# A change to a kernel

A Trainium2 kernel in raw Bass for eight cores. Each change is traced through the code before it is run; then its result is given, and at the end why.

## The inputs

From the reference program:

~~~python
kernel_name = 'mk_xattn_ffn_d2_seqx_r4_8a31a8'
~~~

The reference program's inputs, by name, type and shape, before any split over the cores:

~~~text
x: float32 [16, 256, 256]
ctx_768: float32 [16, 256, 192]
mask_BxS_bk0: bool [16, 256]
L0_xattn_q_w: float32 [256, 256]
L0_xattn_q_b: float32 [256]
L0_xattn_kv_w: float32 [192, 512]
L0_xattn_kv_b: float32 [512]
L0_xattn_proj_w: float32 [256, 256]
L0_xattn_proj_b: float32 [256]
L0_ffn_w_gate: float32 [704, 256]
L0_ffn_w_up: float32 [704, 256]
L0_ffn_w_down: float32 [256, 704]
L1_xattn_Wq: float32 [256, 256]
L1_xattn_Wkv: float32 [512, 192]
L1_ffn_ternary_weight: int32 [256, 256]
L1_ffn_bias: float32 [256]
L1_ffn_act_scale: float32 []
~~~

## The kernel

This version passes the check below. Parts that the changes do not touch are left out, as marked.

~~~python
from contextlib import ExitStack
import concourse.bass as bass
from concourse import mybir
F32 = mybir.dt.float32
F16 = mybir.dt.float16
I32 = mybir.dt.int32
U8 = mybir.dt.uint8
ALU = mybir.AluOpType
ACT = mybir.ActivationFunctionType
AX_X = mybir.AxisListType.X
CORES = 8
P = 128
BATCH, N, C = 16, 256, 256
B = BATCH // CORES
CC = 192
H, D = 16, 16
I = 704
BLK = 16
T = N // P
KC = C // P
CK = CC // 2
IC = 6
# ... lines 23 to 30 stand in the diff
EPS = 1e-5
# ... lines 32 to 40 stand in the diff
    rep = lambda a: a.unsqueeze(2).to_broadcast([P, n, BLK])
    need(step(vec.tensor_reduce(amax, wide(src), AX_X, ALU.max, apply_absolute_value=True)))
    need(step(vec.tensor_scalar(scale, amax, 1.0 / 6.0, 1e-12, ALU.mult, ALU.max)))
    s_inv = step(vec.reciprocal(inv, scale))
    s_scaled = step(vec.tensor_scalar(scaled, scale, gain, None, ALU.mult))
    need(s_inv)
    s_xn = step(vec.tensor_tensor(wide(f0), wide(src), rep(inv), ALU.mult))
    need(s_scaled)
# ... lines 49 to 55 left out
    need(s_sh)
    step(vec.tensor_tensor(sl16, scaled, sh, ALU.subtract))
    s_sh16 = step(vec.tensor_copy(sh16, sh))
    need(s_t)
    s_sum = step(vec.scalar_tensor_tensor(f0, f0, 1.0 - 2.0 ** -22, f1, ALU.mult, ALU.add))
    need(s_sum)
    s_grid = step(vec.tensor_tensor(r16, f0, f1, ALU.subtract))
    need(s_grid)
# ... lines 64 to 71 stand in the diff
        sems = {}
        def sem(name):
            if name not in sems:
                sems[name] = ctx.enter_context(nc.semaphore(name))
            return sems[name]
        def sb(name, shape, dt=F32):
            return ctx.enter_context(nc.sbuf_tensor(name, shape, dt))
        def per_batch(name, shape, dt=F32):
            return [sb(f"{name}{b}", shape, dt) for b in batches]
        banks = ctx.enter_context(nc.psum_tensor("banks", [P, 8, 512], F32))
        bank = lambda n: banks[:, n, :]
# ... lines 83 to 87 left out
        w_kv0 = sb("w_kv0", [P, 2, 2 * C])
# ... lines 89 to 96 left out
        qb = sb("qb", [P, 2])
# ... lines 98 to 113 left out
        ctxT = per_batch("ctxT", [CK + 1, 2, N])
        m_in = per_batch("m_in", [P, T], U8)
        m_f = per_batch("m_f", [P, T])
        y = per_batch("y", [P, T, C])
        stats = {s: per_batch(f"stats_{s}", [P, T, 6]) for s in "PFQL"}
        mean_var = {s: per_batch(f"mean_var_{s}", [P, T, 2]) for s in "PFQL"}
        var_eps = {s: per_batch(f"var_eps_{s}", [P, T]) for s in "PFQL"}
        rstd = {s: per_batch(f"rstd_{s}", [P, T]) for s in "PFQL"}
# ... lines 122 to 134 stand in the diff
        x3b = per_batch("x3b", [P, T, C])
        f_grid = sb("f_grid", [P, T * C], F16)
        f_lo = per_batch("f_scale_lo", [P, 96], F16)
        f_q = per_batch("f_q", [P, 2, T, C], F16)
        f_qT = per_batch("f_qT", [P, 2, KC, N], F16)
# ... lines 140 to 144 left out
        l_x = [f_q[b][:, 0, :, :] for b in batches]
        l_xT = [f_qT[b][:, 0, :, :] for b in batches]
        fills = []
# ... lines 148 to 154 stand in the diff
                pe.wait_ge(sem(f"bank_read{at(name) % SHARED}"), at(name) // SHARED)
        def filled(ins, name):
            ins.then_inc(sem(f"bank_filled{at(name) % SHARED}"), 1)
        def wait_filled(eng, name):
            eng.wait_ge(sem(f"bank_filled{at(name) % SHARED}"), at(name) // SHARED + 1)
        def read(ins, name):
            ins.then_inc(sem(f"bank_read{at(name) % SHARED}"), 1)
        def wait_read(eng, name):
            eng.wait_ge(sem(f"bank_read{at(name) % SHARED}"), at(name) // SHARED + 1)
        rounds = [(l, b) for l in (0, 1) for b in batches]
        round_of = lambda l, b: rounds.index((l, b))
        halves_of = lambda name, rows=P: bank_of(name)[0:rows, :].rearrange("p (c n) -> p c n", c=2)
        block = ctx.enter_context(nc.Block())
        @block.tensor
        def _(pe):
            def transpose32(name, src):
                take_bank(pe, name)
                for c in range(KC):
                    for t in range(T):
                        last = nc.tensor.transpose(bank_of(name)[:, c * N + t * P:c * N + (t + 1) * P],
                                                   src[:, t, c * P:(c + 1) * P], ident[:, :])
                filled(last, name)
            def transpose16(name, srcs, rows=P):
                take_bank(pe, name)
                t16 = bank_of(name).bitcast(F16)
                for n, s in enumerate(srcs):
                    last = nc.tensor.transpose(t16[0:rows, n * P:(n + 1) * P], s, ident16[:, :])
                filled(last, name)
            def features(name, w, xT, rows):
                take_bank(pe, name)
                for m in range(2):
                    for c in range(2):
                        last = nc.tensor.matmul(bank_of(name)[:, m * N:(m + 1) * N],
# ... lines 188 to 190 left out
            def tokens(name, xT, w, rows, col):
                take_bank(pe, name)
                for t in range(T):
                    for c in range(2):
                        last = nc.tensor.matmul(bank_of(name)[:, t * C:(t + 1) * C],
                                                xT[0:rows[c], c, t * P:(t + 1) * P], w[0:rows[c], c, col:col + C],
                                                start=(c == 0), stop=(c == 1))
                filled(last, name)
            def product(dst, a, b, chunks):
                terms = [(p_a, p_b, c) for c in chunks for p_a, p_b in ((0, 0), (1, 0), (0, 1))]
                for n, (p_a, p_b, c) in enumerate(terms):
                    last = nc.tensor.matmul(dst, a(p_a, c), b(p_b, c), start=(n == 0), stop=(n == len(terms) - 1))
                return last
            def weight_t(n, p, k):
                pe.wait_ge(sem(("w_hi_ready", "w_lo_ready")[p]), n + 1)
                at_ = lambda c: (c * KC + k) * P if n < 2 else (k * IC + c) * P
                transpose16(f"W{n}{p}{k}", [w_parts[n % 2][:, p, at_(c):at_(c) + P] for c in range(IC)])
            def weight(n):
# ... lines 209 to 262 stand in the diff
                for t in range(T):
                    name = f"O{l}{b}{t}"
                    take_bank(pe, name)
                    for g in range(4):
                        last = nc.tensor.transpose(bank_of(name)[:, g * P:(g + 1) * P],
                                                   oT[:, g, t * P:(t + 1) * P], ident[:, :])
                    filled(last, name)
# ... lines 270 to 295 left out
            def down(t, b):
                name = f"DN{t}{b}"
                for p in range(2):
                    wait_read(pe, f"H{t}{p}{b}")
# ... lines 300 to 313 left out
            def linear(b):
# ... lines 315 to 317 left out
                take_bank(pe, name)
                for t in range(T):
                    for c in range(KC):
                        last = nc.tensor.matmul(bank_of(name)[:, t * C:(t + 1) * C],
# ... lines 322 to 333 stand in the diff
            for b in batches:
                pe.wait_ge(sem(f"loaded_ctx{b}"), 16)
                features(f"k0{b}", w_kv0, ctxT[b], (CK + 1, CK))
                pe.wait_ge(sem("loaded_q0"), 16)
                pe.wait_ge(sem(f"P_y{b}"), T)
# ... lines 339 to 372 stand in the diff
            gate_or_up("U", 0, 0, 0)
            o_rows(0, 1)
            weight_t(2, 1, 0)
            gate_or_up("G", 0, 1, 0)
            weight_t(2, 1, 1)
            gate_or_up("U", 0, 1, 0)
            project(1)
            tokens("v11", ctxT[1], w_kv1, (CK, CK), C)
# ... lines 381 to 391 left out
            query1_features(0)
            down(0, 1)
# ... lines 394 to 422 stand in the diff
        @block.sync
# ... lines 424 to 447 stand in the diff
                             ).then_inc(sem("out_stored"), 16)
            whole = I // P * P
            for b in batches:
                load(f"ctx{b}", ctxT[b][0:CK, :, :], ctx_t[b].rearrange("(c k) n -> k c n", k=CK))
                if b == 0:
                    load("kv0", w_kv0[0:CK, :, :], kv_w.rearrange("(c p) n -> p c n", p=CK))
                    load("kv0", w_kv0[CK:CK + 1, 0, :], kv_b.unsqueeze(0))
                load(f"x{b}", xr[b][:, :, :], x[b].rearrange("(t p) c -> p t c", p=P))
            load("q0", w_q0[:, :, :], q_w.rearrange("(c p) n -> p c n", p=P))
            with nc.allow_non_contiguous_dma(reason="256 biases, once"):
                load("qb", qb[:, :], q_b.rearrange("(c p) -> p c", p=P))
            sp.wait_ge(sem("pad_zeroed"), 2)
            load("gate", nat["gate"][:, 0:IC - 1, :], w_gate[0:whole, :].rearrange("(c p) n -> p c n", p=P))
# ... lines 461 to 486 stand in the diff
        @block.scalar
        def _(act):
            def load(name, dst, src):
                act.dma_start(dst, src).then_inc(sem(f"loaded_{name}"), 16)
            def copy(name, dst, src):
                wait_filled(act, name)
                read(nc.scalar.activation(dst, src, ACT.Copy), name)
            def parts_hi(w, l, b):
                name = f"{w}{l}{b}"
# ... lines 496 to 510 stand in the diff
                wait_filled(act, name)
                nc.scalar.activation(v_aug[l][b][:, :, :, 0:D],
                                     bank_of(name).rearrange("p (t h d) -> p t h d", t=T, h=H), ACT.Copy
                                     ).then_inc(sem(f"v_ready{l}{b}"), 1)
                act.wait_ge(sem(f"v_ready{l}{b}"), 1)
                act.sem_inc(sem(f"bank_read{at(name) % SHARED}"), 1)
            def weight_part(n, p, k):
                name = f"W{n}{p}{k}"
                t16 = bank_of(name).bitcast(F16)
                if n < 2:
                    copy(name, w_gu[:, p, k, n * I:(n + 1) * I], t16[:, 0:I])
                else:
                    copy(name, w_dn[:, p, :, k * P:(k + 1) * P],
                         t16[:, 0:IP].rearrange("p (c m) -> p c m", c=IC))
            def weight(n):
# ... lines 526 to 540 stand in the diff
                    wait_filled(act, "O{}{}{}".format(*rounds[r - 1], T - 1))
                act.wait_ge(sem("pv_done"), 4 * r + 2 * half + 2)
                nc.scalar.activation(oT[:, 2 * half:2 * half + 2, :],
                                     bank(O_BANK).rearrange("p (g n) -> p g n", g=2), ACT.Copy
                                     ).then_inc(sem("o_bank_read"), 1)
            def copy_max(l, b, f):
                copy(f"M{l}{b}{f}", m_T[l][b][:, f, :], bank_of(f"M{l}{b}{f}").bitcast(F16)[0:H, 0:N])
# ... lines 548 to 562 left out
            def quantized(b):
                copy(f"FT{b}", f_qT[b][:, :, :, :].rearrange("p a c n -> p (a c n)"), bank_of(f"FT{b}").bitcast(F16))
            def bring_table(func):
                nc.scalar.activation(rstd["P"][0][:, :], rstd["P"][1][:, :], func)
            def integers(b):
                copy(f"XI{b}", l_xT[b][:, :, :].rearrange("p c n -> p (c n)"),
                     bank_of(f"XI{b}").bitcast(F16)[:, 0:KC * N])
            for b in batches:
# ... lines 571 to 578 stand in the diff
            load("q1", w_q1[:, :, :], wq1_t.rearrange("(c p) n -> p c n", p=P))
            load("t", nat_t[:, :, :], wt_t.rearrange("(c p) n -> p c n", p=P))
            load("b1", b1[:, :], bias1.partition_broadcast(P))
            load("asc", asc[:, :], act_scale.partition_broadcast(P))
            with nc.allow_non_contiguous_dma(reason="256 bytes a sequence"):
                for b in batches:
# ... lines 585 to 612 stand in the diff
                weight_part(2, c, 1)
            transposed("OX1", 1)
            values_in(1, 1)
# ... lines 616 to 629 left out
            hidden(1, 1)
# ... lines 631 to 654 stand in the diff
            def inverse_deviation(s, b):
                pool.wait_ge(sem(f"{s}_ve{b}"), 1)
                nc.gpsimd.tensor_tensor(rstd[s][b][:, :], var_eps[s][b][:, :], minus_half[:, :], ALU.pow
                                        ).then_inc(sem(f"{s}_rstd{b}"), 1)
            def lo_product(lo, grid, scale, n):
                wide = lambda a: a.rearrange("p (b k) -> p b k", k=BLK)
                return nc.gpsimd.tensor_tensor(wide(lo), wide(grid),
                                               scale[:, 0:n].unsqueeze(2).to_broadcast([P, n, BLK]), ALU.mult)
            def weight(n, name, meanwhile=lambda: None):
                b3 = lambda a: a.rearrange("p (b k) -> p b k", k=BLK)
                src = nat[name][:, :, :].rearrange("p c n -> p (c n)")
                pool.wait_ge(sem("w_inv_ready"), n + 1)
                nc.gpsimd.tensor_tensor(b3(wf0[:, :]), b3(src), w_inv[n][:, :].unsqueeze(2).to_broadcast(
                    [P, IC * C // BLK, BLK]), ALU.mult).then_inc(sem("w_xn_ready"), 1)
                if n == 0:
                    pool.wait_ge(sem("w_xn_ready"), 1)
                    nc.gpsimd.memset(nat["down"][:, :, I:IP], 0.0).then_inc(sem("down_padded"), 1)
                meanwhile()
                pool.wait_ge(sem("w_step_ready"), n + 1)
                nc.gpsimd.tensor_tensor(wf0[:, :], wf0[:, :], wf1[:, :], ALU.add).then_inc(sem("w_rounded"), 1)
                pool.wait_ge(sem("w_rounded"), n + 1)
                nc.gpsimd.tensor_tensor(w_grid[n % 2][:, :], wf0[:, :], wf1[:, :], ALU.subtract
                                        ).then_inc(sem("w_grid_ready"), 1)
# ... lines 678 to 692 left out
            def biased(b):
                pool.wait_ge(sem("loaded_pb"), 16)
                pool.wait_ge(sem(f"P_y{b}"), T)
                for t in range(T):
                    ins = nc.gpsimd.tensor_tensor(xr[b][:, t, :], xr[b][:, t, :], pb[:, :], ALU.add)
                ins.then_inc(sem(f"xb_ready{b}"), 1)
            def add_bias(b):
                pool.wait_ge(sem("loaded_b1"), 16)
                pool.wait_ge(sem(f"x3_ready{b}"), T)
                for t in range(T):
                    ins = nc.gpsimd.tensor_tensor(x3b[b][:, t, :], xr[b][:, t, :], b1[:, :], ALU.add)
                ins.then_inc(sem(f"x3b_ready{b}"), 1)
# ... lines 705 to 711 left out
                                        ).then_inc(sem("ident_ready"), 1)
# ... lines 713 to 722 stand in the diff
            pool.wait_ge(sem("v_aug_zeroed"), 2 * B)
            for l in (0, 1):
                for b in batches:
                    nc.gpsimd.memset(v_aug[l][b][:, :, :, D:D + 1], 1.0).then_inc(sem("v_aug_ones"), 1)
            weight(0, "gate")
            weight_products(0)
            weight(1, "up", lambda: [biased(b) for b in batches])
# ... lines 730 to 748 left out
        def _(dve):
            chain = [0]
            def step(ins):
                chain[0] += 1
                ins.then_inc(sem("dve_chain"), 1)
                return chain[0]
            def need(n):
                dve.wait_ge(sem("dve_chain"), n)
            def normalize(s, src, b, factor=None, meanwhile=lambda: None):
# ... lines 758 to 760 left out
                for t in range(T):
                    need(aggr[t])
                    last = step(nc.vector.bn_aggr(mean_var[s][b][:, t, :], stats[s][b][:, t, :]))
# ... lines 764 to 769 left out
                if factor is not None:
                    last = step(nc.vector.tensor_tensor(rstd_f[s][b][:, :], r[:, :], factor, ALU.mult))
                    r = rstd_f[s][b]
                    need(last)
                for t in range(T):
                    nc.vector.tensor_scalar(y[b][:, t, :], src[:, t, :], mean_var[s][b][:, t, 0:1],
# ... lines 776 to 782 stand in the diff
                        ins = nc.vector.scalar_tensor_tensor(lo[:, m, :], bank_of(name)[:, m * N:(m + 1) * N],
                                                             qb[:, m:m + 1], hi[:, m, :], ALU.add, ALU.subtract)
                else:
                    ins = nc.vector.tensor_tensor(lo, halves_of(name), hi, ALU.subtract)
                read(ins, name)
            def weight_scale(n, name):
                dve.wait_ge(sem(f"loaded_{name}"), 16 if n == 2 else 32)
                amax, scale, t1, sh, scaled = [c[:, :] for c in w_small]
                src = nat[name][:, :, :].rearrange("p c n -> p (c n)").rearrange("p (b k) -> p b k", k=BLK)
# ... lines 792 to 800 left out
                need(step(vec.scalar_tensor_tensor(t1, scaled, 2.0 ** 15 + 1, scaled, ALU.mult, ALU.subtract)))
                need(step(vec.scalar_tensor_tensor(sh, scaled, 2.0 ** 15 + 1, t1, ALU.mult, ALU.subtract)))
                vec.tensor_tensor(w_lo[n][:, :], scaled, sh, ALU.subtract)
                vec.tensor_copy(w_hi[n][:, :], sh).then_inc(sem("w_scale_ready"), 1)
            def weight_step(n):
                dve.wait_ge(sem("w_xn_ready"), n + 1)
                need(step(nc.vector.tensor_scalar(wf1[:, :].bitcast(I32), wf0[:, :].bitcast(I32), 0x7F800000, None,
# ... lines 808 to 828 stand in the diff
                    wait_filled(dve, name)
                    o = bank_of(name).rearrange("p (h c) -> p h c", c=HB)
                    need(step(nc.vector.reciprocal(rsum[b][:, t, :], o[:, :, D])))
                    if l == 1:
                        wait_filled(dve, f"OX{b}")
                    nc.vector.tensor_tensor(o_n[b][:, t, :].rearrange("p (h d) -> p h d", h=H), o[:, :, 0:D],
                                            rsum[b][:, t, :].unsqueeze(2).to_broadcast([P, H, D]), ALU.mult
# ... lines 836 to 840 left out
                    dve.sem_inc(sem(f"bank_read{at(name) % SHARED}"), 1)
# ... lines 842 to 858 left out
            def hidden(t, c, b):
                wait_read(dve, f"G{t}{c}{b}")
# ... lines 861 to 866 left out
                dve.sem_inc(sem(f"bank_read{at(name) % SHARED}"), 1)
            def quantize_hidden(t, b):
                dve.wait_ge(sem(f"hid_ready{b}"), 2 * t + 2)
                if b > 0:
                    dve.wait_ge(sem(f"hq_lo{b - 1}"), t + 1)
                    for p in range(2):
                        wait_filled(dve, f"H{t}{p}{b - 1}")
# ... lines 874 to 896 left out
            def result(b):
                wait_filled(dve, f"LF{b}")
                dve.wait_ge(sem(f"x3b_ready{b}"), 1)
                nc.vector.scalar_tensor_tensor(
                    y[b][:, :, :].rearrange("p t c -> p (t c)"), bank_of(f"LF{b}"), asc[:, 0:1],
                    x3b[b][:, :, :].rearrange("p t c -> p (t c)"), ALU.mult, ALU.add).then_inc(sem(f"res_ready{b}"), 1)
                dve.wait_ge(sem(f"res_ready{b}"), 1)
# ... lines 904 to 910 stand in the diff
                if b == 0:
                    parts_lo("k", 0, b)
            parts_lo("q", 0, 0)
            weight_scale(0, "gate")
# ... lines 915 to 927 stand in the diff
            quantize_input(0)
# ... lines 929 to 931 left out
            need(step(nc.vector.tensor_scalar(asc[:, :], asc[:, :], 1e-5, None, ALU.max)))
            need(step(nc.vector.reciprocal(asc_inv[:, :], asc[:, :])))
# ... lines 934 to 953 left out
            parts_lo("k", 1, 1)
# ... lines 955 to 964 stand in the diff
            outputs(1, 1)
            integers(1)
            result(1)
_INS = ["x", "ctx_768", "mask_BxS_bk0", "L0_xattn_q_w", "L0_xattn_q_b", "L0_xattn_kv_w", "L0_xattn_kv_b",
        "L0_xattn_proj_w", "L0_xattn_proj_b", "L0_ffn_w_gate", "L0_ffn_w_up", "L0_ffn_w_down", "L1_xattn_Wq",
# ... lines 970 to 975 stand in the diff
    from concourse import mybir as _mybir
# ... lines 977 to 979 left out
    for name in _INS:
        a = _np.asarray(inputs[name])
        if name in _TRANSPOSED:
# ... lines 983 to 988 stand in the diff
                part = part.view(_np.int32)
            arrays[f"in_{name}"] = part
        args.append(nc.dram_tensor(f"in_{name}", part.shape, _mybir.dt.from_np(part.dtype),
                                   kind="ExternalInput").ap())
    args.append(nc.dram_tensor("out_0", (B, N, C), F32, kind="ExternalOutput").ap())
# ... lines 994 to 996 left out
~~~

## The check

Each version is built for the chip and then run in the instruction-level simulator with its race detector on. The run must end, and the outputs must be finite and agree with the reference within bounds. A version can fail by a data race, a semaphore race, a deadlock, NaN or inf, wrong values, a read of memory that it has not written, or a refusal by the build. The simulator fills memory that was never written with NaN and refuses most reads of bytes that still belong to an earlier tile. The race detector takes semaphore waits and drains, with what follows from them, as order. Queue order serves between TensorE's matmuls and transposes, except in the row-tile case below; on another engine it does not order a compute instruction's write after an earlier compute instruction's read, whatever the distance. It also counts as data races, when nothing orders them, two engines on one PSUM bank and 32-partition quadrant, reads included; two matmuls from different row tiles of one tiling mode into one bank and quadrant; and two Pool instructions in which different Q7 cores both read or both write the same 16 partitions, the cores being counted from each operand's start partition. A wait on an engine's compute instruction covers its earlier compute instructions. Most reads of SBUF or PSUM bytes last written under another tensor's name are refused, padding included.

## Change 1, to the kernel above

~~~diff
--- before.py
+++ after.py
@@ -23,8 +23,11 @@
 IP = IC * P
 GC = I // 2
 HB = 32
-SROW = 4 * D
-MROW = 96
+NP = H // 2
+HALF = NP // 2
+HROW = P // 2
+SROW = 3 * D
+MROW = SROW + 2
 MSC = 64.0
 MSC_PAIR = 2.0 ** 41 * (1 + 0x5400 / 2.0 ** 23)
 SCALE = float(D) ** -0.5
@@ -32,9 +35,9 @@
 WS = 64.0
 HS = 16.0
 MAGIC = 1.5 * 2.0 ** 23
-SHARED = 3
-FIRST_SHARED = 5
-O_BANK = 4
+SHARED = 7
+O_BANK = 7
+LAG = 7
 def fp4_quantize(vec, step, need, src, n, small, f0, f1, r16, hi, gain, product=None):
     amax, scale, inv, t1, sh, scaled, sh16, sl16 = [c[:, 0:n] for c in small]
     wide = lambda a: a.rearrange("p (b k) -> p b k", k=BLK)
@@ -64,8 +67,6 @@
     return vec.tensor_tensor(wide(hi), wide(r16), rep(sh16), ALU.mult)
 def two_layers(nc, x, ctx_t, mask, q_w, q_b, kv_w, kv_b, proj_w, proj_b, w_gate, w_up, w_down,
                wq1_t, wkv1_t, wt_t, bias1, act_scale, out):
-    parts_dram = {(w, l, b): nc.dram_tensor(f"{w}{l}{b}_parts", [2, H, D, N], F16, kind="Internal").ap()
-                  for w in "qk" for l in (0, 1) for b in range(B)}
     mask = mask.bitcast(U8)
     batches = range(B)
     with ExitStack() as ctx:
@@ -122,13 +123,12 @@
         rstd_f = {s: per_batch(f"rstd_f_{s}", [P, T]) for s in "QL"}
         yT = per_batch("yT", [P, KC, N])
         parts = {w: per_batch(f"{w}_parts", [P, 2, 2, N], F16) for w in "qk"}
-        stack = {w: per_batch(f"{w}_stack", [P, H, N], F16) for w in "qk"}
+        stack = {w: per_batch(f"{w}_stack", [P, NP, N], F16) for w in "qk"}
         v_aug = [per_batch(f"v_aug{l}", [P, T, H, HB]) for l in (0, 1)]
-        negmax = [per_batch(f"negmax{l}", [P, T, H]) for l in (0, 1)]
-        m_parts = [per_batch(f"m_parts{l}", [P, 2, T, 2, H // 2], F16) for l in (0, 1)]
+        negmax = [per_batch(f"negmax{l}", [P, T, 2, NP]) for l in (0, 1)]
+        m_parts = [per_batch(f"m_parts{l}", [P, 2, T, 2, 2, HALF], F16) for l in (0, 1)]
         m_T = [per_batch(f"m_T{l}", [H, 2, N], F16) for l in (0, 1)]
         probs = sb("probs", [P, 8, T * N])
-        max_rows = probs[0:2, 0:H * N // 2 // (T * N), :].rearrange("p s n -> p (s n)").bitcast(F16)
         oT = sb("oT", [P, 4, N])
         rsum = per_batch("rsum", [P, T, H])
         o_n = per_batch("o_n", [P, T, C])
@@ -148,7 +148,7 @@
         def at(name):
             return fills.index(name)
         def bank_of(name):
-            return bank(FIRST_SHARED + at(name) % SHARED)
+            return bank(at(name) % SHARED)
         def take_bank(pe, name):
             fills.append(name)
             if at(name) >= SHARED:
@@ -209,54 +209,64 @@
                 for p in range(2):
                     for k in range(2):
                         weight_t(n, p, k)
-            def scores(l, b, ns):
-                for n in ns:
-                    t, pair, g = n % T, n // T, round_of(l, b) * 16 + n
-                    if g >= 2:
-                        pe.wait_ge(sem("max_taken"), g - 1)
-                    for k in range(2):
-                        h = 2 * pair + k
-                        last = nc.tensor.matmul(bank(g % 2)[:, k * N:(k + 1) * N],
-                                                stack["q"][b][0:MROW, h, t * P:(t + 1) * P],
-                                                stack["k"][b][0:MROW, h, :], start=True, stop=True)
-                    last.then_inc(sem("scores_ready"), 1)
-            def scores_t(l, b, h):
-                g = round_of(l, b) * H + h
-                if g >= 2:
-                    pe.wait_ge(sem("probs_ready"), g - 1)
+            def scores(l, b, p):
+                names = [f"S{l}{b}{2 * p + j}" for j in range(2)]
+                for name in names:
+                    take_bank(pe, name)
+                for t in range(T):
+                    for j, name in enumerate(names):
+                        rows = slice(j * HROW, j * HROW + SROW)
+                        last = nc.tensor.matmul(bank_of(name)[:, t * N:(t + 1) * N],
+                                                stack["q"][b][rows, p, t * P:(t + 1) * P],
+                                                stack["k"][b][rows, p, :], start=True, stop=True)
+                        if t == T - 1:
+                            filled(last, name)
+            def scores_t(l, b, p):
+                if p % HALF == 0:
+                    pe.wait_ge(sem(f"m_stack{l}{b}{p // HALF}"), 32)
+                    pe.wait_ge(sem(f"ones_set{b}"), 1)
+                names = [f"T{l}{b}{2 * p + j}" for j in range(2)]
+                for name in names:
+                    take_bank(pe, name)
                 for c in range(T):
-                    last = nc.tensor.matmul(bank(2 + h % 2)[:, c * N:(c + 1) * N],
-                                            stack["k"][b][:, h, c * P:(c + 1) * P],
-                                            stack["q"][b][:, h, :], start=True, stop=True)
-                last.then_inc(sem("sT_filled"), 1)
-            def values(l, b, g, c):
+                    for j, name in enumerate(names):
+                        rows = slice(j * HROW, j * HROW + MROW)
+                        last = nc.tensor.matmul(bank_of(name)[:, c * N:(c + 1) * N],
+                                                stack["k"][b][rows, p, c * P:(c + 1) * P],
+                                                stack["q"][b][rows, p, :], start=True, stop=True)
+                        if c == T - 1:
+                            filled(last, name)
+            def values(l, b, g):
                 G = round_of(l, b) * 4 + g
-                if c == 0:
-                    pe.wait_ge(sem("probs_ready"), 4 * G + 4)
-                    if G >= 2 and G % 2 == 0:
-                        pe.wait_ge(sem("o_bank_read"), G // 2)
-                for j in range(4):
-                    h = 4 * g + j
-                    last = nc.tensor.matmul(bank(O_BANK)[j * HB:(j + 1) * HB, (g % 2) * N:(g % 2 + 1) * N],
-                                            v_aug[l][b][:, c, h, :], probs[:, h % 8, c * N:(c + 1) * N],
-                                            start=(c == 0), stop=(c == T - 1), skip_group_check=True)
-                if c == T - 1:
-                    last.then_inc(sem("pv_done"), 1)
-            def attend(l, b, g, between=()):
-                if g in (0, 2):
-                    pe.wait_ge(sem(f"m_stack{l}{b}{g // 2}"), 16)
                 if g == 0:
                     pe.wait_ge(sem(f"v_ready{l}{b}"), 1)
                 for j in range(4):
-                    if g < 4:
-                        scores_t(l, b, 4 * g + j)
-                    if j < len(between):
-                        between[j]()
-                    if g > 0 and j in (1, 2):
-                        values(l, b, g - 1, j - 1)
+                    wait_read(pe, f"T{l}{b}{4 * g + j}")
+                if G >= 2 and G % 2 == 0:
+                    pe.wait_ge(sem("o_bank_read"), G // 2)
+                for c in range(T):
+                    for j in range(4):
+                        h = 4 * g + j
+                        last = nc.tensor.matmul(bank(O_BANK)[j * HB:(j + 1) * HB, (g % 2) * N:(g % 2 + 1) * N],
+                                                v_aug[l][b][:, c, h, :], probs[:, h % 8, c * N:(c + 1) * N],
+                                                start=(c == 0), stop=(c == T - 1), skip_group_check=True)
+                last.then_inc(sem("pv_done"), 1)
+            def attend(l, n):
+                if n < B * NP:
+                    if n % NP == 0:
+                        stack_ready(l, n // NP)
+                    scores(l, n // NP, n % NP)
+                if n % HALF == 0 and 0 < n <= B * NP:
+                    u = n // HALF - 1
+                    max_t(l, u // 2, u % 2)
+                m = n - LAG
+                if 0 <= m < B * NP:
+                    scores_t(l, m // NP, m % NP)
+                if m % 2 == 0 and 2 <= m <= B * NP:
+                    values(l, (m - 2) // NP, (m - 2) % NP // 2)
             def max_t(l, b, f):
                 pe.wait_ge(sem(f"m_parts_ready{l}{b}"), f + 1)
-                transpose16(f"M{l}{b}{f}", [m_parts[l][b][:, f, t, :, :].rearrange("p c h -> p (c h)")
+                transpose16(f"M{l}{b}{f}", [m_parts[l][b][:, f, t].rearrange("p j c h -> p (j c h)")
                                             for t in range(T)], H)
             def o_rows(l, b):
                 pe.wait_ge(sem("o_bank_read"), 2 * (round_of(l, b) + 1))
@@ -322,12 +332,9 @@
                                                 l_xT[b][:, c, t * P:(t + 1) * P], w_t[:, c, :],
                                                 start=(c == 0), stop=(c == KC - 1))
                 filled(last, name)
-            def stacks_ready(l, b):
+            def stack_ready(l, b):
                 for w in "kq":
-                    pe.wait_ge(sem(f"{w}{l}_stack{b}"), 64)
-                pe.wait_ge(sem(f"rows_set{b}"), 16)
-                pe.wait_ge(sem(f"stack_zeroed{b}"), 2)
-            step = lambda l, b, n: lambda: scores(l, b, [n])
+                    pe.wait_ge(sem(f"{w}{l}_stack{b}"), 96)
             pe.wait_ge(sem("ctx_ones"), B)
             pe.wait_ge(sem("loaded_kv0"), 32)
             pe.wait_ge(sem("ident_ready"), 2)
@@ -339,34 +346,32 @@
                 transpose32(f"PX{b}", y[b])
                 wait_read(pe, f"PX{b}")
                 features(f"q0{b}", w_q0, yT[b], (P, P))
-            for b in batches:
-                tokens(f"v0{b}", ctxT[b], w_kv0, (CK + 1, CK), C)
-            stacks_ready(0, 0)
-            scores(0, 0, range(0, 9))
+            attend(0, 0)
+            attend(0, 1)
+            tokens("v00", ctxT[0], w_kv0, (CK + 1, CK), C)
+            attend(0, 2)
+            attend(0, 3)
+            tokens("v01", ctxT[1], w_kv0, (CK + 1, CK), C)
+            attend(0, 4)
+            attend(0, 5)
             pe.wait_ge(sem("loaded_kv1"), 16)
             tokens("v10", ctxT[0], w_kv1, (CK, CK), C)
-            max_t(0, 0, 0)
-            scores(0, 0, range(9, 16))
-            stacks_ready(0, 1)
-            scores(0, 1, range(0, 2))
-            max_t(0, 0, 1)
-            attend(0, 0, 0, [step(0, 1, n) for n in range(2, 5)])
-            attend(0, 0, 1, [step(0, 1, n) for n in range(5, 8)])
-            weight(0)
-            max_t(0, 1, 0)
-            attend(0, 0, 2, [step(0, 1, n) for n in range(8, 11)])
-            attend(0, 0, 3, [step(0, 1, n) for n in range(11, 14)])
-            attend(0, 0, 4, [step(0, 1, n) for n in range(14, 16)])
+            for n in range(6, 11):
+                attend(0, n)
+            for n, p, k in ((11, 0, 0), (12, 0, 1), (13, 1, 0), (14, 1, 1)):
+                weight_t(0, p, k)
+                attend(0, n)
+            attend(0, 15)
+            attend(0, 16)
+            attend(0, 17)
             o_rows(0, 0)
-            max_t(0, 1, 1)
-            attend(0, 1, 0)
+            for n in range(18, 21):
+                attend(0, n)
             project(0)
-            attend(0, 1, 1)
+            for n in range(21, 24):
+                attend(0, n)
             weight(1)
-            attend(0, 1, 2)
-            attend(0, 1, 3)
             gate_up(0)
-            attend(0, 1, 4)
             weight_t(2, 0, 0)
             gate_or_up("G", 0, 0, 0)
             weight_t(2, 0, 1)
@@ -394,29 +399,21 @@
             features("k11", w_kv1, ctxT[1], (CK, CK))
             hidden_t(1, 1)
             down(1, 1)
-            stacks_ready(1, 0)
-            scores(1, 0, range(0, 2))
+            attend(1, 0)
+            attend(1, 1)
             query1(1)
-            scores(1, 0, range(2, 4))
+            attend(1, 2)
             query1_features(1)
-            scores(1, 0, range(4, 9))
-            max_t(1, 0, 0)
-            scores(1, 0, range(9, 16))
-            attend(1, 0, 0, [lambda: None, lambda: stacks_ready(1, 1), step(1, 1, 0), step(1, 1, 1)])
-            max_t(1, 0, 1)
-            attend(1, 0, 1, [step(1, 1, n) for n in range(2, 5)])
-            attend(1, 0, 2, [step(1, 1, n) for n in range(5, 9)])
-            attend(1, 0, 3, [step(1, 1, 9), lambda: max_t(1, 1, 0), step(1, 1, 10), step(1, 1, 11)])
-            attend(1, 0, 4, [step(1, 1, n) for n in range(12, 16)])
+            for n in range(3, 18):
+                attend(1, n)
             o_rows(1, 0)
-            attend(1, 1, 0)
-            max_t(1, 1, 1)
-            attend(1, 1, 1)
+            for n in range(18, 21):
+                attend(1, n)
             integers_t(0)
-            attend(1, 1, 2)
+            attend(1, 21)
             linear(0)
-            attend(1, 1, 3)
-            attend(1, 1, 4)
+            for n in range(22, 24):
+                attend(1, n)
             o_rows(1, 1)
             integers_t(1)
             linear(1)
@@ -424,24 +421,29 @@
         def _(sp):
             def load(name, dst, src):
                 sp.dma_start(dst, src).then_inc(sem(f"loaded_{name}"), 16)
-            def store_parts(w, l, b):
-                wait_read(sp, f"{w}{l}{b}")
-                sp.dma_start(parts_dram[w, l, b].rearrange("c (m h) d t -> (h d) c m t", m=2),
-                             parts[w][b][:, :, :, :]).then_inc(sem(f"{w}{l}_stored{b}"), 16)
             def fill_stack(w, l, b):
-                sp.wait_ge(sem(f"stack_zeroed{b}"), 2)
-                sp.wait_ge(sem(f"{w}{l}_stored{b}"), 16)
-                if l > 0:
-                    sp.wait_ge(sem("sT_filled"), H * (round_of(0, b) + 1))
-                for s in range(4):
-                    part = s % 2 if w == "k" else s // 2
-                    sp.dma_start(stack[w][b][s * D:(s + 1) * D, :, :],
-                                 parts_dram[w, l, b][part].rearrange("h d t -> d h t")
-                                 ).then_inc(sem(f"{w}{l}_stack{b}"), 16)
+                if l == 0:
+                    if w == "k":
+                        sp.wait_ge(sem(f"ones_set{b}"), 1)
+                else:
+                    for j in range(2):
+                        wait_read(sp, f"T0{b}{H - 2 + j}")
+                for part in range(2):
+                    if part == 0:
+                        sp.wait_ge(sem(f"{w}{l}_hi{b}"), 2 if (w, l) == ("q", 0) else 1)
+                    else:
+                        wait_read(sp, f"{w}{l}{b}")
+                    for s in {("k", 0): (0, 1), ("k", 1): (2,), ("q", 0): (0, 2), ("q", 1): (1,)}[w, part]:
+                        for j in range(2):
+                            row = j * HROW + s * D
+                            sp.dma_start(stack[w][b][row:row + D, :, :], parts[w][b][:, part, j, :]
+                                         ).then_inc(sem(f"{w}{l}_stack{b}"), 16)
             def load_max(l, b, f):
                 wait_read(sp, f"M{l}{b}{f}")
-                sp.dma_start(stack["q"][b][MROW:MROW + 2, f * H // 2:(f + 1) * H // 2, :],
-                             m_T[l][b][:, f, :]).then_inc(sem(f"m_stack{l}{b}{f}"), 16)
+                for j in range(2):
+                    row = j * HROW + SROW
+                    sp.dma_start(stack["q"][b][row:row + 2, f * HALF:(f + 1) * HALF, :],
+                                 m_T[l][b][j * H // 2:(j + 1) * H // 2, f, :]).then_inc(sem(f"m_stack{l}{b}{f}"), 16)
             def store(b):
                 sp.wait_ge(sem(f"res_ready{b}"), 1)
                 sp.dma_start(out[b].rearrange("(t p) c -> p t c", p=P), y[b][:, :, :]
@@ -461,26 +463,18 @@
             load("gate", nat["gate"][0:I - whole, IC - 1, :], w_gate[whole:I, :])
             load("up", nat["up"][:, 0:IC - 1, :], w_up[0:whole, :].rearrange("(c p) n -> p c n", p=P))
             load("up", nat["up"][0:I - whole, IC - 1, :], w_up[whole:I, :])
-            sp.wait_ge(sem("max_rows_set"), 1)
             for b in batches:
                 for w in "kq":
-                    store_parts(w, 0, b)
                     fill_stack(w, 0, b)
-                    if w == "k":
-                        sp.dma_start(stack["k"][b][MROW:MROW + 2, :, :], max_rows.rearrange("p (h n) -> p h n", h=H)
-                                     ).then_inc(sem(f"rows_set{b}"), 16)
             for b in batches:
                 for f in range(2):
                     load_max(0, b, f)
             for w, b in (("k", 0), ("q", 0), ("k", 1)):
-                store_parts(w, 1, b)
                 fill_stack(w, 1, b)
-            store_parts("q", 1, 1)
-            load_max(1, 0, 0)
             fill_stack("q", 1, 1)
-            load_max(1, 0, 1)
-            for f in range(2):
-                load_max(1, 1, f)
+            for b in batches:
+                for f in range(2):
+                    load_max(1, b, f)
             for b in batches:
                 store(b)
             sp.wait_ge(sem("out_stored"), 16 * B)
@@ -496,15 +490,14 @@
                 wait_filled(act, name)
                 hi = parts[w][b][:, 0, :, :]
                 if l > 0:
-                    act.wait_ge(sem(f"{w}0_stored{b}"), 16)
+                    act.wait_ge(sem(f"{w}0_stack{b}"), 96)
                 if name[0:2] == "q0":
                     act.wait_ge(sem("loaded_qb"), 16)
                     for m in range(2):
-                        ins = nc.scalar.activation(hi[:, m, :], bank_of(name)[:, m * N:(m + 1) * N],
-                                                   ACT.Identity, bias=qb[:, m:m + 1])
+                        nc.scalar.activation(hi[:, m, :], bank_of(name)[:, m * N:(m + 1) * N], ACT.Identity,
+                                             bias=qb[:, m:m + 1]).then_inc(sem(f"{w}{l}_hi{b}"), 1)
                 else:
-                    ins = nc.scalar.activation(hi, halves_of(name), ACT.Copy)
-                ins.then_inc(sem(f"{w}{l}_hi{b}"), 1)
+                    nc.scalar.activation(hi, halves_of(name), ACT.Copy).then_inc(sem(f"{w}{l}_hi{b}"), 1)
             def values_in(l, b):
                 act.wait_ge(sem("v_aug_ones"), 2 * B)
                 name = f"v{l}{b}"
@@ -526,15 +519,24 @@
                 for p in range(2):
                     for k in range(2):
                         weight_part(n, p, k)
-            def exp(l, b, g, heads=range(4)):
-                for h in (4 * g + j for j in heads):
-                    n = round_of(l, b) * H + h
-                    act.wait_ge(sem("sT_filled"), n + 1)
-                    G = n // 4
-                    if n % 4 == 0 and G >= 2:
+            def exp(l, b, p):
+                for h in (2 * p, 2 * p + 1):
+                    name = f"T{l}{b}{h}"
+                    G = round_of(l, b) * 4 + h // 4
+                    wait_filled(act, name)
+                    if h % 4 == 0 and G >= 2:
                         act.wait_ge(sem("pv_done"), G - 1)
-                    nc.scalar.activation(probs[:, h % 8, :], bank(2 + h % 2), ACT.Exp, scale=SCALE
-                                         ).then_inc(sem("probs_ready"), 1)
+                    read(nc.scalar.activation(probs[:, h % 8, :], bank_of(name), ACT.Exp, scale=SCALE), name)
+            def attend(l, n):
+                if n % HALF == 0 and 0 < n <= B * NP:
+                    u = n // HALF - 1
+                    copy_max(l, u // 2, u % 2)
+                m = n - LAG
+                if 0 <= m < B * NP:
+                    exp(l, m // NP, m % NP)
+                if m >= 5 and (m - 5) % HALF == 0:
+                    u = (m - 5) // HALF
+                    copy_o(l, u // 2, u % 2)
             def copy_o(l, b, half):
                 r = round_of(l, b)
                 if r > 0:
@@ -571,8 +573,6 @@
                 parts_hi("k", 0, b)
                 transposed(f"PX{b}", b)
                 parts_hi("q", 0, b)
-            for b in batches:
-                values_in(0, b)
             load("kv1", w_kv1[0:CK, :, :], wkv1_t.rearrange("(c p) n -> p c n", p=CK))
             load("pj", w_pj[:, :, :], proj_w.rearrange("(c p) n -> p c n", p=P))
             load("pb", pb[:, :], proj_b.partition_broadcast(P))
@@ -585,28 +585,25 @@
                     load(f"m{b}", m_in[b][:, :], mask[b].rearrange("(t p) -> p t", p=P))
             act.wait_ge(sem("down_padded"), 1)
             load("down", nat["down"][:, :, 0:I], w_down.rearrange("(c p) n -> p c n", p=P))
+            values_in(0, 0)
+            values_in(0, 1)
+            for n in range(4, 6):
+                attend(0, n)
             values_in(1, 0)
-            copy_max(0, 0, 0)
-            copy_max(0, 0, 1)
-            exp(0, 0, 0)
-            exp(0, 0, 1)
-            weight(0)
-            copy_max(0, 1, 0)
-            exp(0, 0, 2)
-            copy_o(0, 0, 0)
-            exp(0, 0, 3)
-            copy_o(0, 0, 1)
-            copy_max(0, 1, 1)
-            exp(0, 1, 0)
+            for n in range(6, 11):
+                attend(0, n)
+            for n, p, k in ((11, 0, 0), (12, 0, 1), (13, 1, 0), (14, 1, 1)):
+                weight_part(0, p, k)
+                attend(0, n)
+            for n in range(15, 21):
+                attend(0, n)
             transposed("OX0", 0)
-            exp(0, 1, 1)
+            for n in range(21, 24):
+                attend(0, n)
             weight(1)
-            exp(0, 1, 2)
-            copy_o(0, 1, 0)
-            exp(0, 1, 3)
             quantized(0)
             bring_table(ACT.Silu)
-            copy_o(0, 1, 1)
+            attend(0, 24)
             for c in range(2):
                 weight_part(2, c, 0)
                 silu_of(0, c, 0)
@@ -631,24 +628,11 @@
             bring_table(ACT.Exp)
             transposed("QX1", 1)
             parts_hi("q", 1, 1)
-            copy_max(1, 0, 0)
-            exp(1, 0, 0)
-            copy_max(1, 0, 1)
-            exp(1, 0, 1)
-            exp(1, 0, 2)
-            copy_o(1, 0, 0)
-            exp(1, 0, 3, range(0, 2))
-            copy_max(1, 1, 0)
-            exp(1, 0, 3, range(2, 4))
-            copy_o(1, 0, 1)
-            exp(1, 1, 0)
-            copy_max(1, 1, 1)
-            exp(1, 1, 1)
+            for n in range(4, 21):
+                attend(1, n)
             integers(0)
-            exp(1, 1, 2)
-            copy_o(1, 1, 0)
-            exp(1, 1, 3)
-            copy_o(1, 1, 1)
+            for n in range(21, 25):
+                attend(1, n)
             integers(1)
         @block.gpsimd
         def _(pool):
@@ -713,10 +697,8 @@
             nc.gpsimd.memset(nat["gate"][:, IC - 1, :], 0.0).then_inc(sem("pad_zeroed"), 1)
             nc.gpsimd.memset(nat["up"][:, IC - 1, :], 0.0).then_inc(sem("pad_zeroed"), 1)
             for b in batches:
-                for w in "kq":
-                    nc.gpsimd.memset(stack[w][b][:, :, :].bitcast(F32), 0.0).then_inc(sem(f"stack_zeroed{b}"), 1)
-                    if w == "k":
-                        inverse_deviation("P", b)
+                nc.gpsimd.memset(stack["k"][b][:, :, :].bitcast(F32), MSC_PAIR).then_inc(sem(f"ones_set{b}"), 1)
+                inverse_deviation("P", b)
             for l in (0, 1):
                 for b in batches:
                     nc.gpsimd.memset(v_aug[l][b][:, :, :, D:HB], 0.0).then_inc(sem("v_aug_zeroed"), 1)
@@ -776,7 +758,7 @@
                                             r[:, t:t + 1], ALU.subtract, ALU.mult).then_inc(sem(f"{s}_y{b}"), 1)
             def parts_lo(w, l, b):
                 name = f"{w}{l}{b}"
-                dve.wait_ge(sem(f"{w}{l}_hi{b}"), 1)
+                dve.wait_ge(sem(f"{w}{l}_hi{b}"), 2 if (w, l) == ("q", 0) else 1)
                 hi, lo = parts[w][b][:, 0, :, :], parts[w][b][:, 1, :, :]
                 if name[0:2] == "q0":
                     for m in range(2):
@@ -808,21 +790,24 @@
                                                   ALU.bitwise_and)))
                 nc.vector.tensor_scalar(wf1[:, :], wf1[:, :], 1.5 * 2.0 ** 22, 1.5 * 2.0 ** 22, ALU.mult, ALU.max
                                         ).then_inc(sem("w_step_ready"), 1)
-            def maxima(l, b, ns):
-                for n in ns:
-                    t, pair, g = n % T, n // T, round_of(l, b) * 16 + n
-                    dve.wait_ge(sem("scores_ready"), g + 1)
-                    nc.vector.tensor_reduce(negmax[l][b][:, t, 2 * pair:2 * pair + 2],
-                                            bank(g % 2).rearrange("p (h k) -> p h k", h=2), AX_X, ALU.max,
-                                            negate=True).then_inc(sem("max_taken"), 1)
-                    if n in (7, 15):
-                        max_parts(l, b, n // 8)
+            def maxima(l, n):
+                b, p = n // NP, n % NP
+                for j in range(2):
+                    name = f"S{l}{b}{2 * p + j}"
+                    wait_filled(dve, name)
+                    read(nc.vector.tensor_reduce(negmax[l][b][:, :, j, p],
+                                                 bank_of(name).rearrange("p (t k) -> p t k", t=T), AX_X,
+                                                 ALU.max, negate=True), name)
+                if p % HALF == HALF - 1:
+                    max_parts(l, b, p // HALF)
             def max_parts(l, b, f):
-                dve.wait_ge(sem("max_taken"), round_of(l, b) * 16 + 8 * f + 8)
-                dst, src = m_parts[l][b][:, f], negmax[l][b][:, :, f * H // 2:(f + 1) * H // 2]
-                need(step(nc.vector.tensor_scalar(dst[:, :, 0, :], src, 1.0 / MSC, None, ALU.mult)))
-                nc.vector.scalar_tensor_tensor(dst[:, :, 1, :], src, 1.0 / MSC, dst[:, :, 0, :],
-                                               ALU.mult, ALU.subtract).then_inc(sem(f"m_parts_ready{l}{b}"), 1)
+                for h in range(f * H // 2, (f + 1) * H // 2):
+                    wait_read(dve, f"S{l}{b}{h}")
+                src = negmax[l][b][:, :, :, f * HALF:(f + 1) * HALF].rearrange("p t j h -> p (t j) h")
+                hi, lo = [m_parts[l][b][:, f, :, :, c, :].rearrange("p t j h -> p (t j) h") for c in range(2)]
+                need(step(nc.vector.tensor_scalar(hi, src, 1.0 / MSC, None, ALU.mult)))
+                nc.vector.scalar_tensor_tensor(lo, src, 1.0 / MSC, hi, ALU.mult, ALU.subtract
+                                               ).then_inc(sem(f"m_parts_ready{l}{b}"), 1)
             def outputs(l, b):
                 for t in range(T):
                     name = f"O{l}{b}{t}"
@@ -904,7 +889,6 @@
                 dve.sem_inc(sem(f"bank_read{at(f'LF{b}') % SHARED}"), 1)
             for b in batches:
                 nc.vector.memset(ctxT[b][CK:CK + 1, 0, :], 1.0).then_inc(sem("ctx_ones"), 1)
-            nc.vector.memset(max_rows.bitcast(F32), MSC_PAIR).then_inc(sem("max_rows_set"), 1)
             for b in batches:
                 dve.wait_ge(sem(f"loaded_x{b}"), 16)
                 normalize("P", xr[b], b)
@@ -915,13 +899,17 @@
             parts_lo("k", 0, 1)
             parts_lo("q", 0, 1)
             weight_step(0)
-            maxima(0, 0, range(0, 8))
+            for n in range(4):
+                maxima(0, n)
             weight_scale(1, "up")
-            maxima(0, 0, range(8, 16))
+            for n in range(4, 8):
+                maxima(0, n)
             weight_step(1)
-            maxima(0, 1, range(0, 8))
+            for n in range(8, 12):
+                maxima(0, n)
             weight_scale(2, "down")
-            maxima(0, 1, range(8, 16))
+            for n in range(12, 16):
+                maxima(0, n)
             weight_step(2)
             outputs(0, 0)
             add_projection(0)
@@ -955,10 +943,11 @@
             add_down(0, 1)
             add_down(1, 1)
             query1(1)
-            maxima(1, 0, range(0, 4))
+            for n in range(3):
+                maxima(1, n)
             parts_lo("q", 1, 1)
-            maxima(1, 0, range(4, 16))
-            maxima(1, 1, range(0, 16))
+            for n in range(3, 16):
+                maxima(1, n)
             outputs(1, 0)
             integers(0)
             result(0)
@@ -970,6 +959,7 @@
         "L1_xattn_Wkv", "L1_ffn_ternary_weight", "L1_ffn_bias", "L1_ffn_act_scale"]
 _SPLIT = _INS[0:3]
 _TRANSPOSED = ["ctx_768", "L1_xattn_Wq", "L1_xattn_Wkv", "L1_ffn_ternary_weight"]
+_PAIRED = ["L0_xattn_q_w", "L0_xattn_q_b", "L0_xattn_kv_w", "L0_xattn_kv_b", "L1_xattn_Wq", "L1_xattn_Wkv"]
 def kernel(**inputs):
     import numpy as _np
     import concourse.bacc as _bacc
@@ -983,6 +973,9 @@
             a = _np.swapaxes(a, -1, -2)
         if name == "L1_ffn_act_scale":
             a = a.reshape(1)
+        if name in _PAIRED:
+            a = _np.concatenate([a[..., 0:C].reshape(a.shape[:-1] + (NP, 2, D)).swapaxes(-1, -3)
+                                 .swapaxes(-2, -3).reshape(a.shape[:-1] + (C,)), a[..., C:]], axis=-1)
         for core, arrays in enumerate(per_core):
             part = _np.ascontiguousarray(a[core * B:(core + 1) * B] if name in _SPLIT else a)
             if part.dtype == _np.bool_:
~~~

### Trace

1. Hunks in order.
- Constants: NP=8, HALF=4, HROW=64, SROW=48, MROW=50, SHARED=7 (banks 0-6), O_BANK=7, LAG=7.
- The DRAM bounce `parts_dram` goes; `stack` becomes [P, 8, N]; `negmax` and `m_parts` gain a pair axis; `max_rows` goes.
- `bank_of` starts at bank 0.
- PE: `scores`, `scores_t` and `max_t` use shared banks S*, T* and M*, `values` writes O_BANK, and `attend` calls them; `stack_ready` waits 96.
- PE schedule rewritten for both layers.
- SP: `fill_stack` copies SBUF to SBUF; `load_max` uses two DMAs.
- ACT: `q0_hi` counts 2; `exp`, `attend` and the order change; `values_in` moves behind the `down` load.
- Pool: memset of the k stack to MSC_PAIR, `ones_set`.
- DVE: `maxima` and `max_parts`.
- Host: `_PAIRED` column permutation.

2. Host layout against `fill_stack`. `reshape(NP, 2, D)`, `swapaxes(-1, -3)`, `swapaxes(-2, -3)` give (2, D, NP), so feature = j*128 + d*8 + p for head 2p+j. The source `parts[w][b][:, part, j, :]` has partition d*8+p; the destination `stack[row:row + D, :, :]` walks d, p, token. The element orders agree. Does the shape mismatch [16,8,256] against [128,256] break the DMA? The removed `load_max` paired [2,8,256] with [16,256] in the same way. The Trainium skill's DMA page warns of non-leading dims that step partitions; here each side steps partitions only in dim 0. The q bias is loaded `(c p) -> p c` with the same permutation, and the k half of kv_b too; V columns stay through `a[..., C:]`.

3. Terms and initial bytes. k: hi at s=0,1, lo at s=2. q: hi at s=0,2, lo at s=1. The product is hi·hi + hi·lo + lo·hi. Three slots times two j is 6 DMAs, 96, equal to `stack_ready`. Is anything unwritten read? `scores` reads rows 0-47 and 64-111, all filled. `scores_t` adds rows 48-49 and 112-113: in k from the memset (bits 0x54005400, two halves of 64.0), in q from `load_max`. Rows 50-63 and 114-127 are never read. The k fill waits `ones_set` before overwriting the memset, and `scores_t` waits for it again.

4. Max path. `negmax[:, :, j, p]` takes [P,T] from a bank viewed [P,T,N]. In `max_parts`, t and j have strides 16 and 8 on both sides, so `(t j)` merges. `max_t` emits rows j*8+c*4+h; `load_max` takes rows j*8 to j*8+7 into [2,4,256], c then h. Two DMAs make 32, as waited. `max_parts` waits S heads 8f to 8f+7, exactly pairs 4f to 4f+3.

5. Row tiles. Can two row tiles meet in one bank? `scores` takes two consecutive fills, so banks k and k+1 mod 7 differ; inside one bank only one row start is used for both halves. A later fill of that bank passes `take_bank`, which waits for the reader. The operand starts 0 and 64 with 48 or 50 rows are start positions the TensorE page allows. `start=True` on both column halves is harmless since nothing accumulates.

6. Reuse of `parts` and `stack`. Layer 1 `parts_hi` waits `{w}0_stack{b}` 96, so all six DMA reads are finished, including the lo copies; `parts_lo` follows `hi`. q0's two activations each increment, and both consumers wait 2. Layer 1 `fill_stack` waits for T heads 14 and 15 both, one per row tile, so the earlier PE reads are covered. `load_max(1, ...)` follows those waits on SP.

7. Fills, first layer. Indices: k00,PX0,q00,k01,PX1,q01 = 0-5; S0-S3 = 6-9; v00=10; S4-S7 = 11-14; v01=15; S8,S9 = 16,17; M000=18; S10,S11 = 19,20; v10=21; S12-S15 = 22-25; T0,T1 = 26,27. Fill 17 needs v00 read, and ACT now first waits `down_padded`. Is that a cycle? Pool raises it after `w_xn_ready`, which needs DVE `weight_scale(0, "gate")`, itself after only the first batches' work and the gate load that SP issues before `fill_stack`. None of it needs fill 17. Fill 23 needs S8, read after `weight_scale(1)`, which needs only loaded data. Fill 25 needs M000, copied in ACT `attend(0, 4)`, before T0. T0 waits for `load_max(0,0,0)`, queued after fills that are already satisfiable.

8. Middle. n=8: S of b1 = 28,29, M001=30, T2,T3 = 31,32. Fill 33 needs T0, read by ACT at n=7. Fill 35 needs S of b1 head 0: DVE `maxima` 8 after `weight_step(1)`, which Pool serves. Fill 41 is W000, which ACT takes just before its `attend(0, 11)`; fill 48 reuses its bank. ACT and PE list W parts and attends in the same order.

9. `probs` and O_BANK. `values` for G waits four T reads. `exp` of group G waits `pv_done` G-1, so slot h%8 is free. G=2 at n=13 waits `o_bank_read` 1, from ACT n=12 (m=5), which needs `pv_done` 2 from PE n=11. G=4 at n=17 waits 2, from ACT n=16, which needs 4 from PE n=15. G=6 at n=21 waits 3, from ACT n=20, which needs O001 (after PE n=17) and `pv_done` 6 (n=19). The last copy is ACT n=24 with `pv_done` 8 from PE n=23. Within each quadrant c=0 starts and c=1 accumulates; only other quadrants come between, so no bits are cleared.

10. Layer 1. PE: S0-S3, query1, S4,S5, q11. DVE takes pairs 0-2 before `parts_lo("q",1,1)`, so q11's bank, eight fills in, is free. SP fills q11 before `load_max(1,0,0)`; the first T of this layer comes at n=7, after q11. The tail: ACT `integers(0)` lies between n=20 and n=21, as PE has `integers_t(0)`. `o_rows(1, 1)` waits 8, supplied by ACT n=24 before `integers(1)`.

11. Semaphores. `bank_read{k}` gains one increment per fill, and the next fill of that bank waits for it, so increments from ACT and DVE are ordered. The bodies of `project`, `gate_up` and `weight_products` are left out; the fills of `project` and `gate_up` cannot be numbered exactly, but the printed order of their callers agrees on each engine.

12. No fault was found. The riskiest new access is layer 1's DMA overwrite of `stack` while row-tiled matmuls may still read it; `wait_read(sp, f"T0{b}{H - 2 + j}")` for both j closes it. The remaining doubt is a slot cycle inside the unprinted helpers. The forecast is a pass.

Verdict before the run: it passes the check (chance of passing: 80 in 100).

### Result

The version passed the check. It also gave the right result on a Trainium2 chip.

## Why change 1 passed

A near version failed with a data race:

~~~text
RaceCondition: Serialization hazard (Pool instruction with Q7 core 2 writing SBUF partitions 32-47 then Pool instruction with Q7 core 0 writing SBUF partitions 32-47): the earlier instruction is Pool instruction #12 and engine Pool is only synchronized with Pool instructions through #7 when the current instruction issues; two Q7 cores both reading, or both writing, the same 16 SBUF partitions at the same time can corrupt data and hang the Pool engine (seen on trn2 hardware). Make the Pool engine wait for the earlier instruction's completion before it issues the current one.
Earlier instruction:
[cut]
~~~

From that version to this one (the hunks that bear on the fault; 4 others are left out):

~~~diff
--- before.py
+++ after.py
@@ -225,5 +225,5 @@
                 if p % HALF == 0:
                     pe.wait_ge(sem(f"m_stack{l}{b}{p // HALF}"), 32)
-                    pe.wait_ge(sem(f"ones_set{b}"), 2)
+                    pe.wait_ge(sem(f"ones_set{b}"), 1)
                 names = [f"T{l}{b}{2 * p + j}" for j in range(2)]
                 for name in names:
@@ -425,5 +425,5 @@
                 if l == 0:
                     if w == "k":
-                        sp.wait_ge(sem(f"ones_set{b}"), 2)
+                        sp.wait_ge(sem(f"ones_set{b}"), 1)
                 else:
                     for j in range(2):
@@ -698,7 +698,5 @@
             nc.gpsimd.memset(nat["up"][:, IC - 1, :], 0.0).then_inc(sem("pad_zeroed"), 1)
             for b in batches:
-                for j in range(2):
-                    nc.gpsimd.memset(stack["k"][b][j * HROW + HB:(j + 1) * HROW, :, :].bitcast(F32), MSC_PAIR
-                                     ).then_inc(sem(f"ones_set{b}"), 1)
+                nc.gpsimd.memset(stack["k"][b][:, :, :].bitcast(F32), MSC_PAIR).then_inc(sem(f"ones_set{b}"), 1)
                 inverse_deviation("P", b)
             for l in (0, 1):
~~~

The place most easily broken is the Pool initialisation of the k stack. The near version ran, for each `j`, a memset on `stack["k"][b][j * HROW + HB:(j + 1) * HROW, :, :]`, that is partitions 32-63 and then 96-127. Pool cores are counted from the operand's start partition, so on the first of these core 0 writes partitions 32-47. The message names core 2 writing 32-47 and then core 0 writing them, with Pool synchronized only through #7 while the earlier instruction is #12. A write in which core 0 holds 32-47 starts at partition 32, as the j=0 memset does; one in which core 2 holds them starts at partition 0, as the `nat["up"]` padding just before it does. The message as printed cuts off the pair, so which instruction is #12 is not shown.

The present line, `nc.gpsimd.memset(stack["k"][b][:, :, :].bitcast(F32), MSC_PAIR).then_inc(sem(f"ones_set{b}"), 1)`, starts at partition 0, so each core keeps its own 16 partitions as in the neighbouring memsets. One increment per batch agrees with both waits of 1. The deciding rule is the checker's, given in the message.

The whole-tile memset also writes rows that the k DMAs later fill; `fill_stack` waits for `ones_set` first. The row-tiled matmuls keep apart because a pair's two heads take consecutive banks, distinct modulo 7.

The trace in hindsight. The forecast was right, but the Pool risk that broke the near version was never tested: step 3 treats the memset as a source of bytes and looks at the `ones_set` waits behind it, and no step looks at its start partition or Pool neighbours. Steps 5, 6 and 9 close the bank, reuse and accumulation risks.

Step 8's "Fill 41 is W000" and "fill 48 reuses its bank" were recounted: T0-T3 take 26, 27, 31, 32, S of batch 1 pairs 0-2 take 28, 29, 33, 34, 37, 38, and the S pair of n=11 takes 42, 43 after W000 at 41; so 41 and 48 hold.

Step 11 rested on left-out bodies; the pass settles the slot-cycle doubt of step 12 in the simulator.

To carry over. When a change adds or reshapes a Pool write, check its start partition against the neighbouring unsynchronized Pool instructions: where the ranges overlap, a different start puts different Q7 cores on the same 16 partitions.
